# A change to a kernel

A Trainium2 kernel in Tile. Each change is traced through the code before it is run; then its result is given, and at the end why.

## The inputs

From the reference program:

~~~python
kernel_name = 'mk_adj_resnorm_d4_adj_512_239d31'
~~~

The reference program's inputs, by name, type and shape:

~~~text
x: float32 [3327, 512]
adj: int32 [3327, 3327]
L0_gnn_W: float32 [8, 512, 64]
L0_gnn_a1: float32 [8, 64]
L0_gnn_a2: float32 [8, 64]
L1_gnn_W_self: float32 [512, 512]
L1_gnn_b_self: float32 [512]
L1_gnn_W_nb: float32 [512, 512]
L1_gnn_b_nb: float32 [512]
L1_gnn_W_comb: float32 [1024, 512]
L1_gnn_b_comb: float32 [512]
L2_gnn_W_nb: float32 [512, 512]
L2_gnn_b_nb: float32 [512]
L2_gnn_W_line: float32 [512, 512]
L2_gnn_b_line: float32 [512]
L3_gnn_W: float32 [4, 128, 128]
L3_gnn_a: float32 [4, 256]
~~~

## The kernel

This version passes the check below. Parts that the changes do not touch are left out, as marked.

~~~python
from contextlib import ExitStack
import concourse.bass as bass
import concourse.tile as tile
from concourse import mybir
from concourse.masks import make_identity
from concourse._compat import with_exitstack
# ... lines 7 to 12 stand in the diff
U32 = mybir.dt.uint32
I16 = mybir.dt.int16
AF = mybir.ActivationFunctionType
ALU = mybir.AluOpType
AX = mybir.AxisListType
PSUM = bass.MemoryType.PSUM
DRAM = bass.MemoryType.DRAM
P = 128
# ... lines 21 to 26 left out
def general_path(
    ctx: ExitStack,
# ... lines 29 to 40 left out
    l2_w_nb: bass.AP,
    l2_b_nb: bass.AP,
    l2_w_line: bass.AP,
# ... lines 44 to 47 left out
):
    nc = tc.nc
    N, D = x.shape
    NB = (N + P - 1) // P
    NP = NB * P
    LAST = N - (NB - 1) * P
    DC = D // P
    def row(src, n, rows=P):
        return bass.AP(tensor=src.tensor, offset=src.offset, ap=[[0, rows], [1, n]])
    const = ctx.enter_context(tc.tile_pool(name="const", bufs=1))
    dram = ctx.enter_context(tc.tile_pool(name="dram", bufs=1, space=DRAM))
    ident = const.tile([P, P], F32, name="ident")
    make_identity(nc, ident)
    ident_b = const.tile([P, P], BF16, name="ident_b")
    nc.vector.tensor_copy(ident_b, ident)
# ... lines 63 to 72 left out
    if LAST < P:
# ... lines 74 to 103 left out
    def layernorm_store(fin, y, b, dst):
        st = fin.tile([P, 6], F32, name="st")
        nc.vector.bn_stats(st, y)
        mv = fin.tile([P, 2], F32, name="mv")
        nc.vector.bn_aggr(mv, st)
        rs = fin.tile([P, 1], F32, name="rs")
# ... lines 110 to 118 left out
    def columns_to_rows(ps, pool, dst, cols, n):
        for c0 in range(0, n, P):
            k = min(P, n - c0)
            pt = ps.tile([P, P], F32, name="pt_rows", tag="tr")
# ... lines 123 to 126 left out
    def gat(lname, src, dst, H, OUT, load_weights, first):
        FUSED = OUT < P
        M = OUT + 1 if FUSED else OUT
        HM = H * M
        with ExitStack() as lay:
            keep = lay.enter_context(tc.tile_pool(name=lname + "keep", bufs=1))
# ... lines 133 to 143 left out
            with tc.tile_pool(name=lname + "pw", bufs=1) as wp, \
                    tc.tile_pool(name=lname + "px", bufs=3) as xp, \
                    tc.tile_pool(name=lname + "pp", bufs=2, space=PSUM) as ps:
# ... lines 147 to 153 left out
                for b in range(NB):
                    xb = xp.tile([P, D], F32, name="xb")
                    load_block(xb, src, b)
                    pt = ps.tile([P, DC, P], F32, name="pt")
                    for c in range(DC):
                        nc.tensor.transpose(pt[:, c, :], xb[:, c * P:(c + 1) * P], ident)
                    xt = xp.tile([P, DC, P], F32, name="xt")
# ... lines 161 to 178 left out
            with ExitStack() as pa:
                one = pa.enter_context(tc.tile_pool(name=lname + "a1", bufs=1))
                two = pa.enter_context(tc.tile_pool(name=lname + "a2", bufs=2))
# ... lines 182 to 216 left out
            with tc.tile_pool(name=lname + "s", bufs=2) as sp, \
                    tc.tile_pool(name=lname + "sp", bufs=2, space=PSUM) as ps:
# ... lines 219 to 232 left out
            with ExitStack() as pm:
                one = pm.enter_context(tc.tile_pool(name=lname + "m1", bufs=1))
                two = pm.enter_context(tc.tile_pool(name=lname + "m2", bufs=2))
# ... lines 236 to 243 left out
                with tc.tile_pool(name=lname + "cp", bufs=1, space=PSUM) as ps:
# ... lines 245 to 252 left out
                G = 512 // M
                for b0, nb in chunks(7):
                    W = nb * P
# ... lines 256 to 261 left out
                    for h in range(H):
                        ur = two.tile([P, 2, 7 * P], F32, name="ur")
                        for s in range(2):
                            r0 = (h * 2 + s) * NB + b0
                            nc.sync.dma_start(ur[:, s, :W], row(uv_d[r0:r0 + nb, :], W))
                        acc = ps.tile([P, 2, 512], F32, name="acc")
# ... lines 268 to 301 left out
                        for q0 in range(0, nb, G):
                            n = min(G, nb - q0)
                            pt = ps.tile([P, G, M], F32, name="pt", tag="tr")
# ... lines 305 to 322 left out
    def aggregate(lname, src, dst, edge, rrow, load_weights, dense):
        with ExitStack() as lay:
            one = lay.enter_context(tc.tile_pool(name=lname + "1", bufs=1))
            two = lay.enter_context(tc.tile_pool(name=lname + "2", bufs=2))
            three = lay.enter_context(tc.tile_pool(name=lname + "3", bufs=3))
            fin = lay.enter_context(tc.tile_pool(name=lname + "f", bufs=2))
            pa = lay.enter_context(tc.tile_pool(name=lname + "pa", bufs=1, space=PSUM))
            ps = lay.enter_context(tc.tile_pool(name=lname + "ps", bufs=2, space=PSUM))
            weights = load_weights(one, two, ps)
# ... lines 332 to 334 left out
            for b0, nb in chunks(4):
                W = nb * P
# ... lines 337 to 340 left out
                acc = pa.tile([P, DC, 512], F32, name="acc")
# ... lines 342 to 348 left out
                at = two.tile([P, DC, 4 * P], F32, name="at")
                for c in range(DC):
                    nc.vector.tensor_mul(at[:, c, :W], acc[:, c, :W], rr[:, :W])
                xt = two.tile([P, DC, 4 * P], F32, name="xt")
                for c in range(DC):
                    pt = ps.tile([P, 512], F32, name="pt")
# ... lines 355 to 358 left out
    def transposed_weight(one, two, ps, src, name):
        wt = one.tile([P, DC, D], F32, name=name)
        raw = two.tile([P, DC, D], F32, name="raw", bufs=1)
        nc.sync.dma_start(raw, src.rearrange("(c p) d -> p c d", p=P))
        for c in range(DC):
            pt = ps.tile([P, 512], F32, name="pt")
# ... lines 365 to 368 left out
    def l0_weights(wp, xp):
        H, _, OUT = l0_w.shape
# ... lines 371 to 374 left out
        for s, src in enumerate((l0_a1, l0_a2)):
# ... lines 376 to 380 left out
    def l1_weights(one, two, ps):
        ws = one.tile([P, DC, D], F32, name="ws")
        nc.sync.dma_start(ws, l1_w_self.rearrange("(c p) o -> p c o", p=P))
        wn = one.tile([P, DC, D], F32, name="wn")
        nc.sync.dma_start(wn, l1_w_nb.rearrange("(c p) o -> p c o", p=P))
        wc = one.tile([P, 2 * DC, D], F32, name="wc")
# ... lines 387 to 394 left out
    def l1_dense(one, fin, ps, weights, b0, nb, at, xt, xr, dst):
        ws, wn, wc, bc, bs = weights
        W = nb * P
        comb = one.tile([P, 2 * DC, 4 * P], F32, name="comb")
        for s, (w, v) in enumerate(((ws, xt), (wn, at))):
            for o in range(DC):
                pt = ps.tile([P, 512], F32, name="pt")
# ... lines 402 to 405 left out
        for q in range(nb):
            po = ps.tile([P, D], F32, name="po")
            for c in range(2 * DC):
                nc.tensor.matmul(po, comb[:, c, q * P:(q + 1) * P], wc[:, c, :],
# ... lines 410 to 417 left out
    def l2_weights(one, two, ps):
        wn = transposed_weight(one, two, ps, l2_w_nb, "wn")
        wl = transposed_weight(one, two, ps, l2_w_line, "wl")
# ... lines 421 to 424 left out
        return wn, wl, bn, bl
    def l2_dense(one, fin, ps, weights, b0, nb, at, xt, xr, dst):
        wn, wl, bn, bl = weights
        for q in range(nb):
            z = []
            for name, w, bias, v in (("xj", wn, bn, at), ("xi", wl, bl, xt)):
# ... lines 431 to 435 left out
                nc.vector.tensor_add(zz, po, bias)
                nc.vector.scalar_tensor_tensor(zz, zz, SAGE_ALPHA, zz, ALU.mult, ALU.max)
                z.append(zz)
            y = fin.tile([P, D], F32, name="e")
            nc.vector.scalar_tensor_tensor(y, z[0], nonempty[:, b0 + q:b0 + q + 1], z[1], ALU.mult, ALU.add)
# ... lines 441 to 443 left out
    def l3_weights(wp, xp):
        H, K, OUT = l3_w.shape
        Q = OUT // 4
        raw = wp.tile([P, H, 4, Q], F32, name="raw")
        nc.sync.dma_start(raw.rearrange("p h s q -> p h (s q)"), l3_w.rearrange("h p o -> p h o"))
        neg = wp.tile([P, H, 4, Q], F32, name="neg")
        nc.vector.tensor_scalar(neg, raw, -1.0, None, ALU.mult)
        w = wp.tile([P, DC, H, OUT], F32, name="w")
        r, i, j, k = range(4)
        table = (((raw, r), (raw, i), (raw, j), (raw, k)),
                 ((neg, i), (raw, r), (raw, k), (neg, j)),
                 ((neg, j), (neg, k), (raw, r), (raw, i)),
                 ((neg, k), (raw, j), (neg, i), (raw, r)))
        for c in range(4):
            for s in range(4):
                part, at = table[c][s]
                nc.vector.tensor_copy(w[:, c, :, s * Q:(s + 1) * Q], part[:, :, at, :])
        a = wp.tile([P, 2, H, OUT], F32, name="a")
# ... lines 462 to 465 left out
    gat("l3", xs_d[2], out, l3_w.shape[0], l3_w.shape[2], l3_weights, False)
HEAVY = ((0, 9, 14, 120, 9, 3), (9, 18, 14, 120, 9, 3), (18, 27, 14, 120, 9, 3))
CAPS = (0, 19, 15, 13, 11, 10, 10, 9, 9, 8, 8, 7, 7, 7, 7, 7, 6, 6, 6, 6, 6, 6, 6, 6, 5, 5)
SLOTS = (0, 48, 40, 40, 32, 32, 32, 32, 32) + (24,) * 17
# ... lines 470 to 479 stand in the diff
        self.cuts, self.L, self.K, self.rounds, self.at = cuts, L, K, rounds, at
        self.idx = pool.tile([P, L], U32, name=f"idx{name}")
        self.dst = pool.tile([P, L], BF16, name=f"dst{name}")
        self.nmid = pool.tile([P, 1], F32, name=f"nmid{name}")
class Banks:
    def __init__(self, rest, **pools):
        self.rest, self.pools, self.shared = rest, pools, {}
    def tile(self, *args, **kw):
        tag = kw.pop("tag", kw["name"])
# ... lines 489 to 503 stand in the diff
    def __init__(self):
        self.live = []
    def add(self, stages):
        self.live.append(stages)
    def step(self):
        for stages in list(self.live):
            if next(stages, self) is self:
                self.live.remove(stages)
    def drain(self, between=lambda: None):
        while self.live:
            self.step()
            between()
@with_exitstack
def sparse_path(ctx, tc, flag_i, x, adj, l0_w, l0_a1, l0_a2, l1_w_self, l1_b_self, l1_w_nb, l1_b_nb,
                l1_w_comb, l1_b_comb, l2_w_nb, l2_b_nb, l2_w_line, l2_b_line, l3_w, l3_a, out):
    nc = tc.nc
    N, D = x.shape
    NB = (N + P - 1) // P
    NP = NB * P
    LAST = N - (NB - 1) * P
    DC = D // P
    HW = NP // 2
    assert LAST == P - 1 and NB % 2 == 0
    def row(src, n, rows=P):
        return bass.AP(tensor=src.tensor, offset=src.offset, ap=[[0, rows], [1, n]])
    def pool_in(lay, name, bufs=1, **kw):
        return lay.enter_context(tc.tile_pool(name=name, bufs=bufs, reuse_waits="tile", **kw))
    const = pool_in(ctx, "s_const")
    dram = ctx.enter_context(tc.tile_pool(name="s_dram", bufs=1, space=DRAM))
    keep = pool_in(ctx, "s_keep")
    lists = []
    for b in range(NB):
        parts = HEAVY if b == 0 else ((0, SEGMENTS[b], CAPS[b], SLOTS[b], SEGMENTS[b], 1),)
        total = parts[-1][1]
        lists.append([])
        for q, (s0, s1, L, K, n, rounds) in enumerate(parts):
            cuts = [int(NP * ((s0 + (s1 - s0) * s / n) / total) ** 2) // 2 * 2 for s in range(n + 1)]
            cuts = [c for i, c in enumerate(cuts) if i in (0, n) or c >= 8 * rounds]
            lists[b].append(EdgeList(keep, f"{b}_{q}", cuts, L, K, rounds, sum(map(len, lists)) - 0))
# ... lines 543 to 555 left out
    def iota(name, n, dtype, step, base, mult, pool=const):
        t = pool.tile([P, n], dtype, name=name)
        nc.gpsimd.iota(t, pattern=[[step, n]], base=base, channel_multiplier=mult,
                       allow_small_or_imprecise_dtypes=True)
        return t
    ident = const.tile([P, P], F32, name="s_ident")
    make_identity(nc, ident)
    ones = const.tile([P, P], F32, name="s_ones")
    nc.gpsimd.memset(ones, 1.0)
    place = iota("place", LMAX * P, I16, 1, 0, 0)
# ... lines 566 to 572 left out
    before = const.tile([P, P], F32, name="before")
# ... lines 574 to 577 left out
    step = const.tile([P, P], F32, name="step")
# ... lines 579 to 584 left out
    H0, _, OUT0 = l0_w.shape
    H3, _, OUT3 = l3_w.shape
    ROWS = N + 2
    t0_d = dram.tile([ROWS, H0 * (OUT0 + 2)], F32, name="t0_d")
    t1_d = dram.tile([ROWS, 3 * D], BF16, name="t1_d")
    z1_d = dram.tile([NP, D], F32, name="z1_d")
    t2_d = dram.tile([ROWS, 3 * D], BF16, name="t2_d")
    t3_d = dram.tile([ROWS, H3 * (OUT3 + 2)], F32, name="t3_d")
    def rows_of(b):
        return [(0, P)] if b < NB - 1 else [(0, 112), (112, LAST)]
    def store(dst_d, b, t, shift=0):
        for p0, p1 in rows_of(b):
            nc.sync.dma_start(dst_d[shift + b * P + p0:shift + b * P + p1, :], t[p0:p1])
    def load(t, src_d, b):
        if b == NB - 1:
            nc.gpsimd.memset(t[96:P, :], 0.0)
        for p0, p1 in rows_of(b):
            nc.sync.dma_start(t[p0:p1], src_d[b * P + p0:b * P + p1, :])
    def transposed(pool, ps, src, xsum=None, b=0):
        pt = ps.tile([P, DC, P], F32, name="pt", tag="tr")
        for c in range(DC):
            nc.tensor.transpose(pt[:, c, :], src[:, c * P:(c + 1) * P], ident)
        xt = pool.tile([P, DC, P], F32, name="xt")
        if xsum is None:
            nc.scalar.copy(xt, pt)
            return xt
        n = LAST if b == NB - 1 else P
        for c in range(DC):
            nc.scalar.activation(xt[:, c, :n], pt[:, c, :n], AF.Identity, accum_out=xsum[:, c, b:b + 1])
        if n < P:
            nc.scalar.copy(xt[:, :, n:], pt[:, :, n:])
        return xt
    def times(ps, xt, w):
        po = ps.tile([P, D], F32, name="po")
        for c in range(DC):
            nc.tensor.matmul(po, xt[:, c, :], w[:, c], start=c == 0, stop=c == DC - 1)
        return po
    def moments(fin, y):
        st = fin.tile([P, 6], F32, name="st")
        nc.vector.bn_stats(st, y)
        mv = fin.tile([P, 2], F32, name="mv")
        nc.vector.bn_aggr(mv, st)
        return mv
    def rstd(fin, mv):
        for _ in range(AHEAD):
            yield
        rs = fin.tile([P, 1], F32, name="rs")
        nc.gpsimd.tensor_scalar(rs, mv[:, 1:2], EPS, 1.0, ALU.add, ALU.mult)
        nc.gpsimd.tensor_tensor(rs, rs, mhalf, ALU.pow)
        yield
        return rs
    def root(fin, mv):
        r0 = fin.tile([P, 1], F32, name="r0")
        nc.scalar.activation(r0, mv[:, 1:2], AF.Sqrt, bias=eps)
        yield
        nc.vector.reciprocal(r0, r0)
        rs = fin.tile([P, 1], F32, name="rs")
        nc.vector.scalar_tensor_tensor(rs, mv[:, 1:2], EPS, r0, ALU.add, ALU.mult)
        nc.vector.scalar_tensor_tensor(rs, rs, -0.5, r0, ALU.mult, ALU.mult)
        nc.vector.scalar_tensor_tensor(rs, rs, 1.5, r0, ALU.add, ALU.mult)
        return rs
    def pieces(t3, t, src=None):
        src = t if src is None else src
        nc.scalar.copy(t3[:, 0], src)
        yield
        nc.vector.tensor_sub(t, src, t3[:, 0])
        yield
        nc.scalar.copy(t3[:, 1], t)
        yield
# ... lines 654 to 659 stand in the diff
            nc.gpsimd.memset(ab[1][:, HW - 1:], 0)
        def fetch(b):
            ab = abs_[b % len(abs_)]
            for s in range(2):
# ... lines 664 to 669 left out
        def masks(b, ab):
            ms = []
            for s in range(2):
                m = m0[:, s * HW:(s + 1) * HW] if b == 0 else big.tile([P, HW], BF16, name="m", bufs=2)
                nc.scalar.activation(m, ab[s], AF.Sign, accum_out=half[:, s, b:b + 1])
                ms.append(m)
# ... lines 676 to 678 left out
        for b in range(NB):
            ab = fetch(b + 1) if b + 1 < NB else None
            val = big.tile([P, NP], U16, name="val")
# ... lines 682 to 684 left out
            if many:
                nc.vector.tensor_add(deg[:, b:b + 1], half[:, 0, b:b + 1], half[:, 1, b:b + 1])
                lone = mid.tile([P, 1], F32, name="lone")
                nc.vector.tensor_scalar(lone, deg[:, b:b + 1], 0.0, None, ALU.is_equal)
            for q, l in enumerate(lists[b]):
                L, K, cuts, rounds, a = l.L, l.K, l.cuts, l.rounds, l.at
# ... lines 691 to 695 left out
                cand = mid.tile([P, n, 8], F32, name="cand")
                for s in range(len(cuts) - 1):
# ... lines 698 to 703 left out
                    if s == (len(cuts) - 1) // 2:
                        if q == 0 and ab is not None:
# ... lines 706 to 708 left out
                sl = mid.tile([P, K + 1], F32, name="sl")
# ... lines 710 to 715 left out
                some = mid.tile([P, K], F32, name="some")
# ... lines 717 to 736 left out
                W = K + 2
                G = min(SPAN, 512 // W)
# ... lines 739 to 763 left out
    def groups():
        for b in range(NB):
            at = 0
            for l in lists[b]:
                n = -(-l.L // GROUP)
                c0 = 0
# ... lines 770 to 783 left out
    def select(pool, which, c0, g, dtype=F32, s=None):
# ... lines 785 to 789 left out
    class Gat:
        def __init__(self, name, table, H, OUT, w, wa, k):
            self.table, self.H, self.OUT, self.w, self.wa, self.k = table, H, OUT, w, wa, k
            self.M = OUT + 2
            self.fall = keep.tile([P, 3 * H, NB], F32, name=name + "fall")
            self.own = keep.tile([P, 3, 2 * H, NB], BF16, name=name + "own")
            self.xsum = keep.tile([P, DC, NB], F32, name=name + "xsum")
# ... lines 797 to 802 left out
        def write(self, b, pool, pw, pf):
            H, OUT = self.H, self.OUT
            tb = pool.tile([P, H, self.M], F32, name="tg")
# ... lines 806 to 811 left out
        def finish(self, pool, ps):
            H, OUT = self.H, self.OUT
# ... lines 814 to 822 left out
            pt = ps.tile([P, DC, P], F32, name="ptm", tag="tr")
            nc.tensor.transpose(pt[:2 * H, 0, :], mx, ident)
            mc = pool.tile([2 * H, 1], F32, name="mc")
            nc.vector.tensor_reduce(mc, pt[:2 * H, 0, :], AX.X, ALU.max)
            dg = pool.tile([2 * H, 2 * H], F32, name="dgm")
            nc.vector.tensor_scalar(dg, ident[:2 * H, :2 * H], mc, None, ALU.mult)
            pb = ps.tile([P, 512], F32, name="pb", tag="tr")
# ... lines 830 to 833 left out
            nc.vector.tensor_scalar(mean[:, :, OUT + 1], bc[0:1, :H], GAT_ALPHA, None, ALU.mult)
            for r in range(2):
                nc.sync.dma_start(self.table[r:r + 1, :], mean.rearrange("p h m -> p (h m)"))
# ... lines 837 to 839 left out
            nc.vector.scalar_tensor_tensor(sh, sh, GAT_ALPHA, sh, ALU.mult, ALU.max)
# ... lines 841 to 843 left out
            nc.vector.scalar_tensor_tensor(v, f1, GAT_ALPHA, sh, ALU.mult, ALU.subtract)
            for _ in pieces(self.own, self.fall[:, H:, :]):
                pass
            sp = pool.tile([P, H], F32, name="sp")
            nc.vector.tensor_add(sp, bc[:, :H], bc[:, H:])
            mxs = pool.tile([P, 1], F32, name="mxs")
            nc.vector.tensor_reduce(mxs, sp, AX.X, ALU.max)
            nc.vector.tensor_scalar(spread[:, self.k:self.k + 1], mxs, RANGE, None, ALU.is_gt)
        def group(self, item, pools, accs, done, sall=None):
            b, l, c0, g, at = item
            ring, sp, pacc, pone = pools
            H, OUT, M = self.H, self.OUT, self.M
            hh = H // 2
            G = gather(ring, self.table, l, c0, g)
            far = sp.tile([P, GROUP * P], I16, name="far")
            nc.scalar.activation(far[:, :g * P], place[:, c0 * P:(c0 + g) * P], AF.Abs, bias=l.nmid, scale=2.0)
            yield
            have = kept(sall, b, at, g)
            ds = sp.tile([P, GROUP * P], BF16, name="ds")
            nc.vector.tensor_scalar(ds[:, :g * P], far[:, :g * P], dgs[:, l.at:l.at + 1], None, ALU.is_lt)
            yield
            pe = pone.tile([P, GROUP, 2, H], F32, name="pe")
            for c in range(g):
                for k in range(3):
                    nc.tensor.matmul(pe[:, c], ds[:, c * P:(c + 1) * P], self.own[:, k, :, b],
                                     start=k == 0, stop=k == 2)
            yield
            sc = sp.tile([P, GROUP, 2, H], F32, name="sc")
            Gh = G.rearrange("p c (h m) -> p c h m", m=M)
            nc.vector.tensor_tensor(sc[:, :g], pe[:, :g], Gh[:, :, :, OUT:].rearrange("p c h s -> p c s h"), ALU.add)
            nc.vector.tensor_tensor(sc[:, :g, 0], sc[:, :g, 0], sc[:, :g, 1], ALU.max)
            w = pone.tile([P, GROUP, H], F32, name="w")
            nc.scalar.activation(w[:, :g], sc[:, :g, 0], AF.Exp)
            nc.scalar.activation(Gh[:, :, :, OUT], sc[:, :g, 0], AF.Exp)
            if have is None:
# ... lines 879 to 885 stand in the diff
                                 w[:, :g].rearrange("p c (h o) -> p (c h) o", o=1).to_broadcast([P, g * H, OUT]))
            yield
            if at == 0:
                accs[b] = [pacc.tile([P, hh, M], F32, name="acc") for s in range(2)]
            for c in range(g):
                for s in range(2):
                    nc.tensor.matmul(accs[b][s], S[:, c, :], G[:, c, s * hh * M:(s + 1) * hh * M],
                                     start=at + c == 0, stop=at + c == chunks_of[b] - 1)
            ring.done()
            if at + g == chunks_of[b]:
                done(b, accs.pop(b))
        def summed(self, fin, acc, xb):
            H, OUT = self.H, self.OUT
# ... lines 899 to 901 left out
            for s in range(2):
                nc.vector.tensor_scalar(rden[:, s], acc[s][:, :, OUT:OUT + 1], 1e-30, None, ALU.max)
            nc.vector.reciprocal(rden, rden)
            for s in range(2):
                nc.vector.tensor_mul(h[:, s], acc[s][:, :, :OUT], rden[:, s].to_broadcast([P, hh, OUT]))
# ... lines 907 to 912 left out
            mv = moments(fin, e)
            rs = yield from rstd(fin, mv)
            return e, mv, rs
# ... lines 916 to 919 left out
                nc.vector.tensor_mul(pr, w[:, c], a[:, s])
                nc.vector.tensor_reduce(wa[:, c, s * H:(s + 1) * H], pr, AX.X, ALU.add)
    wpool = pool_in(ctx, "s_w")
    bias1 = wpool.tile([P, D], F32, name="bias1")
# ... lines 924 to 950 stand in the diff
        g0 = Gat("g0", t0_d, H0, OUT0, w0, wa0, 0)
        next(made)
        score_weights(wa0, xp, w0, a0, H0, OUT0)
        def projection(b):
            load(xres[b], x, b)
            yield
            xt = transposed(xp, ps, xres[b], g0.xsum, b)
            yield
            pw, pf = g0.products(ps, xt)
# ... lines 960 to 966 stand in the diff
            bs = wp.tile([P, 2 * DC, 1], F32, name="bs")
            with nc.allow_non_contiguous_dma(reason="two small biases"):
                nc.sync.dma_start(bs[:, :DC, 0], l1_b_self.rearrange("(c p) -> p c", p=P))
                nc.sync.dma_start(bs[:, DC:, 0], l1_b_nb.rearrange("(c p) -> p c", p=P))
            for s, (src, o) in enumerate(((l1_w_self, wx), (l1_w_nb, wn))):
                for i in range(DC):
                    raw = xp.tile([P, D], F32, name="raw")
                    nc.sync.dma_start(raw, src[i * P:(i + 1) * P, :])
                    yield
                    rt = transposed(xp, ps, raw)
                    yield
                    po = times(ps, rt, wc[:, s * DC:(s + 1) * DC, :])
                    nc.scalar.copy(o[:, i, :], po)
            pb = ps.tile([P, D], F32, name="po")
            for k in range(2 * DC):
                bb = wp.tile([P, P], F32, name="bb", bufs=2)
                nc.vector.tensor_copy(bb, bs[:, k].to_broadcast([P, P]))
# ... lines 984 to 997 stand in the diff
                    nc.vector.scalar_tensor_tensor(m0, so_far, KEEP, m0, ALU.is_le, ALU.mult)
                for c0 in range(0, NB, 8):
                    g = min(8, NB - c0)
                    yield
                    pt = banks.tile([P, 8, P], BF16, name="lp")
                    for c in range(g):
                        nc.tensor.transpose(pt[:, c, :], m0[:, (c0 + c) * P:(c0 + c + 1) * P], ident16)
                    nc.scalar.activation(o[:, c0:c0 + g, :], pt[:, :g, :], AF.Identity, saturate=False)
        ready, whole = -1, True
        def more(n=1):
            nonlocal ready, whole
            for k in range(n):
                b = next(made, None)
                whole = b is not None or ready == NB - 1
                ready = ready if b is None else b
        fused = Stages()
        for t in range(NB):
            work.add(projection(t))
            work.step()
# ... lines 1017 to 1020 left out
                fused.add(first_rows())
            fused.step()
        work.drain(more)
        fused.drain(more)
# ... lines 1025 to 1033 stand in the diff
    def layer0(b, acc):
        work.add(layer0_end(b, acc))
    def layer0_end(b, acc):
# ... lines 1037 to 1043 stand in the diff
        t3 = fin.tile([P, 3, D], BF16, name="t3", bufs=2)
# ... lines 1045 to 1054 stand in the diff
            more()
        work.add(g0.group(item, pools, accs, layer0))
# ... lines 1057 to 1063 stand in the diff
    nc.vector.tensor_add(deg, half[:, 0, :], half[:, 1, :])
    nc.vector.tensor_scalar(rdeg, deg, 1.0, None, ALU.max)
# ... lines 1066 to 1086 stand in the diff
            G = gather(ring, table, l, c0, g)
            yield
            S = select(sp, l.dst, c0, g, BF16, kept(sall, b, at, g))
        yield
# ... lines 1091 to 1128 stand in the diff
            y = fin.tile([P, D], F32, name="e")
            nc.vector.scalar_tensor_tensor(y, acc, rdeg[:, b:b + 1], zb, ALU.mult, ALU.add)
            nc.vector.tensor_add(y, y, bias1)
            nc.vector.scalar_tensor_tensor(y, y, 0.0, xres[b], ALU.max, ALU.add)
            mv = moments(fin, y)
            rs = yield from root(fin, mv)
            x2 = xres[b]
            scaled(x2, y, mv, rs)
            yield
            xt = transposed(xts, ps, x2)
            yield
            po = times(ps, xt, wn2)
            yield
# ... lines 1142 to 1182 stand in the diff
        w3 = wp.tile([P, DC, H3, OUT3], F32, name="w3")
        wa3 = wp.tile([P, DC, 2 * H3], F32, name="wa3")
        g3 = Gat("g3", t3_d, H3, OUT3, w3, wa3, 1)
        def score_parts():
            Q = OUT3 // 4
            raw3 = wp.tile([P, H3, 4, Q], F32, name="raw3")
            nc.sync.dma_start(raw3.rearrange("p h s q -> p h (s q)"), l3_w.rearrange("h p o -> p h o"))
            a3 = wp.tile([P, 2, H3, OUT3], F32, name="a3")
            for s in range(2):
# ... lines 1192 to 1197 stand in the diff
                    o, src = w3[:, c, :, s * Q:(s + 1) * Q], raw3[:, :, abs(part), :]
                    if part < 0:
                        nc.scalar.mul(o, src, -1.0)
                    else:
# ... lines 1202 to 1210 stand in the diff
            nc.scalar.mul(y, acc, rnear if b == 0 else rdeg[:, b:b + 1])
            yield
            nc.vector.scalar_tensor_tensor(y, y, SAGE_ALPHA, y, ALU.mult, ALU.max)
            nc.vector.tensor_add(y, y, xres[b])
            mv = moments(fin, y)
            rs = yield from root(fin, mv)
            scaled(xres[b], y, mv, rs)
            yield
            xt = transposed(fin, ps, xres[b], g3.xsum, b)
            yield
# ... lines 1221 to 1244 stand in the diff
            bad = fin.tile([P, 2, NL], F32, name="bad")
            nc.vector.memset(bad, 0.0)
            n0 = len(HEAVY)
            found = fin.tile([P, NB], F32, name="found")
            nc.vector.tensor_copy(found[:, 1:], cnt[:, n0:])
            nc.vector.tensor_reduce(found[:, 0:1], cnt[:, :n0], AX.X, ALU.add)
            nc.vector.tensor_tensor(bad[:, 0, :NB], deg, found, ALU.not_equal)
            nc.vector.tensor_add(bad[:, 1, :], starts, dgs)
            room = fin.tile([P, NL], F32, name="room")
            for ls in lists:
                for l in ls:
                    nc.gpsimd.memset(room[:, l.at:l.at + 1], float(l.L * P))
            yield
            nc.vector.tensor_tensor(bad[:, 1, :], bad[:, 1, :], room, ALU.is_gt)
            tot = fin.tile([P, 2], F32, name="tot")
            nc.vector.tensor_reduce(tot[:, 0:1], bad, AX.XY, ALU.add)
            nc.vector.tensor_reduce(tot[:, 1:2], spread, AX.X, ALU.add)
            nc.vector.tensor_add(tot[:, 0:1], tot[:, 0:1], tot[:, 1:2])
            yield
# ... lines 1264 to 1274 stand in the diff
    pool = ctx.enter_context(tc.tile_pool(name="flagp", bufs=1))
    flag_i = pool.tile([1, 1], I32, name="flag_i")
    sparse_path(tc, flag_i, *args)
    again = nc.values_load(flag_i[0:1, 0:1], min_val=0, max_val=1 << 20)
# ... lines 1279 to 1284 left out
def kernel(**inputs):
# ... lines 1286 to 1292 left out
    for name in _INS:
        a = _np.ascontiguousarray(inputs[name])
        arrays[f"in_{name}_dram"] = a
        args.append(nc.dram_tensor(f"in_{name}_dram", a.shape, _mybir.dt.from_np(a.dtype), kind="ExternalInput").ap())
    for i, (shape, dtype) in enumerate(_OUTS):
        dt = _mybir.dt.from_np(_np.dtype(dtype))
        args.append(nc.dram_tensor(f"out_{i}_dram", shape, dt, kind="ExternalOutput").ap())
# ... lines 1300 to 1304 left out
~~~

## The check

Each version is built for the chip and then run in the instruction-level simulator with its race detector on. The run must end, and the outputs must be finite and agree with the reference within bounds. A version can fail by a data race, a semaphore race, a deadlock, NaN or inf, wrong values, a read of memory that it has not written, or a refusal by the build. The simulator fills memory that was never written with NaN and refuses most reads of bytes that still belong to an earlier tile. Tile gives a tile its slot at its first write; tiles of one tag take their slots in the order in which the code first writes them, while other ready work may be reordered; a deadlock over slots is found when the kernel is built.

## Change 1, to the kernel above

~~~diff
--- before.py
+++ after.py
@@ -7,6 +7,7 @@
 F32 = mybir.dt.float32
 BF16 = mybir.dt.bfloat16
 FP8 = mybir.dt.float8e4
+F32R = mybir.dt.float32r
 I32 = mybir.dt.int32
 I8 = mybir.dt.int8
 U16 = mybir.dt.uint16
@@ -470,10 +471,11 @@
 SEGMENTS = (0, 16, 12, 10, 9, 8, 8, 8, 7, 7, 7, 7, 7, 6, 6, 6, 6, 6, 6, 6, 6, 6, 6, 6, 6, 6)
 GROUP = 4
 SPAN = 10
-LATE = 4
+LATE = 10
 AHEAD = 2
-EARLY = 12
-L0RING = 22
+LATE0 = 16
+RING = 22 * 528
+MORE = 3072
 RANGE = 60.0
 class EdgeList:
     def __init__(self, pool, name, cuts, L, K, rounds, at):
@@ -489,15 +491,17 @@
         tag = self.shared.get(tag, tag)
         return self.pools.get(tag, self.rest).tile(*args, tag=tag, **kw)
 class Ring:
-    def __init__(self, pool, n, width, dtype):
-        self.n, self.at, self.live = n, 0, []
-        self.t = pool.tile([P, n, width], dtype, name="gt")
+    def __init__(self, width, *tiles):
+        self.parts = [t[:, :t.shape[1] // width * width].rearrange("p (n w) -> p n w", w=width) for t in tiles]
+        self.part, self.at, self.live = 0, 0, []
     def take(self, g):
-        at = self.at if self.at + g <= self.n else 0
-        self.at = at + g
-        assert all(at + g <= a or a + n <= at for a, n in self.live)
-        self.live.append((at, g))
-        return self.t[:, at:at + g, :]
+        if self.at + g > self.parts[self.part].shape[1]:
+            self.part, self.at = (self.part + 1) % len(self.parts), 0
+        part, at = self.part, self.at
+        self.at += g
+        assert all(part != q or at + g <= a or a + n <= at for q, a, n in self.live)
+        self.live.append((part, at, g))
+        return self.parts[part][:, at:at + g, :]
     def done(self):
         self.live.pop(0)
 class Stages:
@@ -654,6 +658,10 @@
         nc.vector.tensor_sub(t3[:, 2], t, t3[:, 1])
     def scaled(o, y, mv, rs):
         nc.vector.tensor_scalar(o, y, mv[:, 0:1], rs, ALU.subtract, ALU.mult)
+    def scaled_by_act(o, y, fin, mv, rs):
+        nm = fin.tile([P, 1], F32, name="nm")
+        nc.vector.scalar_tensor_tensor(nm, mv[:, 0:1], -1.0, rs, ALU.mult, ALU.mult)
+        nc.scalar.activation(o, y, AF.Identity, bias=nm, scale=rs)
     def structure(big, mid, ps, m0):
         abs_ = [[big.tile([P, HW], I32, name=f"ab{k}{s}") for s in range(2)] for k in range(1)]
         for ab in abs_:
@@ -879,7 +887,7 @@
                 S = select(sp, l.dst, c0, g)
             else:
                 S = sp.tile([P, GROUP, P], F32, name="sel")
-                nc.scalar.copy(S[:, :g], have)
+                nc.scalar.activation(S[:, :g], have, AF.Identity)
             yield
             Gc = G.rearrange("p c (h m) -> p (c h) m", m=M)
             nc.vector.tensor_mul(Gc[:, :, :OUT], Gc[:, :, :OUT],
@@ -924,27 +932,32 @@
     row0 = wpool.tile([P, NB, P], FP8, name="row0")
     near0 = wpool.tile([P, NB, P], FP8, name="near0")
     xres = [wpool.tile([P, D], F32, name=f"xres{b}") for b in range(NB)]
-    lay = ExitStack()
-    big = pool_in(lay, "l0big")
+    lay, listlay, wxlay = ExitStack(), ExitStack(), ExitStack()
+    rows = pool_in(ctx, "s_rows").tile([P, RING], F32, name="gt")
+    big = pool_in(listlay, "l0big")
+    def lent(n, dtype=F32):
+        nonlocal free
+        at, free = free, free + n * mybir.dt.size(dtype) // 4
+        return rows[:, at:free].bitcast(dtype)
+    free = 0
     code = iota("code", NP, U16, 1, 2, 0, big)
-    mid = pool_in(lay, "l0mid")
-    wlay = pool_in(lay, "l1w")
-    wx = wlay.tile([P, DC, D], F32, name="wx")
-    wn = wlay.tile([P, DC, D], F32, name="wn1")
+    mid = pool_in(listlay, "l0mid")
+    wx = pool_in(wxlay, "l1wx", side="right").tile([P, DC, D], F32, name="wx")
+    wn = pool_in(lay, "l1wn", side="right").tile([P, DC, D], F32, name="wn1")
     work = Stages()
     with ExitStack() as pro:
-        wp = pool_in(pro, "l0pw")
-        xp = pool_in(pro, "l0px", 2)
+        wp = pool_in(pro, "l0pw", side="right")
+        xp = pool_in(pro, "l0px", 2, side="right")
         ps2 = pool_in(pro, "l0pp2", 2, space=PSUM)
         ps1 = pool_in(pro, "l0pp1", 1, space=PSUM)
         ps = Banks(ps1, po=ps2, tr=ps2)
         banks = Banks(ps1, pv=ps2)
-        m0 = wp.tile([P, NP], BF16, name="m0")
+        m0 = lent(NP, BF16)
         made = structure(big, mid, banks, m0)
-        w0 = wp.tile([P, DC, H0, OUT0], F32, name="w0")
+        w0 = lent(DC * D).rearrange("p (c h o) -> p c h o", c=DC, h=H0)
         for c in range(DC):
             nc.sync.dma_start(w0[:, c], l0_w[:, c * P:(c + 1) * P, :].rearrange("h p o -> p h o"))
-        a0 = wp.tile([P, 2, H0, OUT0], F32, name="a0")
+        a0 = lent(2 * D).rearrange("p (s h o) -> p s h o", s=2, h=H0)
         for s, src in enumerate((l0_a1, l0_a2)):
             nc.sync.dma_start(a0[:, s].rearrange("p h o -> p (h o)"), row(src, H0 * OUT0))
         wa0 = wp.tile([P, DC, 2 * H0], F32, name="wa0")
@@ -960,7 +973,7 @@
             yield
             g0.write(b, xp, pw, pf)
         def fused_weights():
-            wc = wp.tile([P, 2 * DC, D], F32, name="wc")
+            wc = lent(2 * DC * D).rearrange("p (c o) -> p c o", o=D)
             nc.sync.dma_start(wc, l1_w_comb.rearrange("(c p) o -> p c o", p=P))
             bc = wp.tile([P, D], F32, name="bcomb")
             nc.sync.dma_start(bc, row(l1_b_comb, D))
@@ -984,14 +997,14 @@
                 nc.tensor.matmul(pb, bb, wc[:, k, :], start=k == 0, stop=k == 2 * DC - 1)
             nc.vector.tensor_add(bias1, pb, bc)
         def first_rows():
-            zero = wp.tile([1, 3 * D], BF16, name="zero")
+            zero = lent(3 * D, BF16)[0:1, :]
             nc.gpsimd.memset(zero, 0.0)
             for r in range(2):
                 nc.sync.dma_start(t1_d[r:r + 1, :], zero)
                 nc.sync.dma_start(t2_d[r:r + 1, :], zero)
             ident16 = wp.tile([P, P], BF16, name="ident16")
             nc.vector.tensor_copy(ident16, ident)
-            so_far = wp.tile([P, NP], I16, name="so_far")
+            so_far = lent(NP, I16)
             nc.vector.tensor_tensor_scan(so_far, m0, m0, 0.0, ALU.add, ALU.bypass)
             for o in (row0, near0):
                 if o is near0:
@@ -1025,9 +1038,9 @@
         g0.finish(xp, ps)
         while not whole:
             more()
-    pools = (Ring(pool_in(lay, "l0g"), L0RING, H0 * (OUT0 + 2), F32), pool_in(lay, "l0s", 2),
+    pools = (Ring(H0 * (OUT0 + 2), rows), pool_in(lay, "l0s", 2, side="right"),
              pool_in(lay, "l0pa", 4, space=PSUM), pool_in(lay, "l0p1", 1, space=PSUM))
-    fin = pool_in(lay, "l0f")
+    fin = pool_in(lay, "l0f", side="right")
     ps = pools[3]
     banks.rest, banks.pools, banks.shared = ps, {}, dict(lp="tr", pv="po")
     accs, xin = {}, {}
@@ -1037,7 +1050,7 @@
         yield
         x1 = xres[b]
         e, mv, rs = yield from g0.summed(fin, acc, x1)
-        scaled(x1, e, mv, rs)
+        scaled_by_act(x1, e, fin, mv, rs)
         xt = transposed(fin, ps, x1)
         yield
         tb = fin.tile([P, D], F32, name="tb", bufs=2)
@@ -1045,10 +1058,25 @@
         for _ in pieces(t3, tb, times(ps, xt, wn)):
             pass
         store(t1_d, b, t3.rearrange("p s d -> p (s d)"), 2)
+        if b >= NB - LATE0:
+            return
         yield
         zb = fin.tile([P, D], F32, name="tb", bufs=2)
         nc.scalar.copy(zb, times(ps, xt, wx))
         store(z1_d, b, zb)
+    wn2 = None
+    def transposed_weights():
+        for src, o in ((l2_w_nb, wn2), (l2_w_line, wl2)):
+            for k in range(DC):
+                raw = rawp.tile([P, D], F32, name="raw")
+                nc.sync.dma_start(raw, src[k * P:(k + 1) * P, :])
+                yield
+                yield
+                pt = ps.tile([P, DC, P], F32, name="pt", tag="tr")
+                for c in range(DC):
+                    nc.tensor.transpose(pt[:, c, :], raw[:, c * P:(c + 1) * P], ident)
+                nc.scalar.copy(o[:, :, k * P:(k + 1) * P], pt)
+    w2lay = ExitStack()
     for item in groups():
         b = item[0]
         while ready < b:
@@ -1057,7 +1085,15 @@
         more()
         work.step()
         more()
-    assert ready == NB - 1
+        if ready == NB - 1 and wn2 is None:
+            listlay.close()
+            extra = pool_in(ctx, "s_more").tile([P, MORE], F32, name="gx")
+            sp = pool_in(ctx, "s_sel", 3)
+            wp = pool_in(w2lay, "l2w")
+            wn2 = wp.tile([P, DC, D], F32, name="wn2")
+            wl2 = wp.tile([P, DC, D], F32, name="wl2")
+            rawp = pool_in(lay, "l2raw", 2)
+            work.add(transposed_weights())
     work.drain()
     lay.close()
     ctx.enter_context(tc.manual_schedule())
@@ -1066,21 +1102,22 @@
     nc.vector.tensor_scalar(rnear, rdeg[:, 0:1], KEEP, None, ALU.min)
     nc.vector.reciprocal(rdeg, rdeg)
     nc.vector.reciprocal(rnear, rnear)
-    def mean_items():
+    def first_items():
         for c0 in range(0, NB, GROUP):
             yield 0, None, c0, min(GROUP, NB - c0), c0
+    def other_items():
         for item in groups():
             if item[0] > 0:
                 yield item
-    def mean_group(item, table, whole0, ring, sp, pacc, accs, done, sall=None):
+    def mean_group(item, table, whole0, done, sall=None):
         b, l, c0, g, at = item
         n = NB if b == 0 else chunks_of[b]
         if b == 0:
             G = ring.take(g)
             for c in range(g):
-                rows = LAST if c0 + c == NB - 1 else P
+                m = LAST if c0 + c == NB - 1 else P
                 r0 = 2 + (c0 + c) * P
-                (nc.gpsimd if c0 < EARLY else nc.sync).dma_start(G[:rows, c, :], table[r0:r0 + rows, :])
+                nc.gpsimd.dma_start(G[:m, c, :], table[r0:r0 + m, :])
             S = whole0[:, c0:c0 + g, :]
             yield
         else:
@@ -1091,38 +1128,38 @@
         if at == 0:
             accs[b] = pacc.tile([P, D], F32, name="acc")
         for c in range(g):
-            rows = LAST if b == 0 and c0 + c == NB - 1 else P
+            m = LAST if b == 0 and c0 + c == NB - 1 else P
             for k in range(3):
-                nc.tensor.matmul(accs[b], S[:rows, c, :], G[:rows, c, k * D:(k + 1) * D],
+                nc.tensor.matmul(accs[b], S[:m, c, :], G[:m, c, k * D:(k + 1) * D],
                                  start=at + c + k == 0, stop=k == 2 and at + c == n - 1)
         ring.done()
         if at + g == n:
             done(b, accs.pop(b))
+    ends = Stages()
+    def both():
+        work.step()
+        ends.step()
+    ring = Ring(3 * D, rows.bitcast(BF16), extra.bitcast(BF16))
+    mlay = ExitStack()
+    pacc = pool_in(mlay, "l1pa", 2, space=PSUM)
+    summed2 = []
     with ExitStack() as lay:
-        ring, sp = Ring(pool_in(lay, "l1g"), 19, 3 * D, BF16), pool_in(lay, "l1s", 3)
         fin = pool_in(lay, "l1f", 2)
-        wp = pool_in(lay, "l2w")
-        wn2 = wp.tile([P, DC, D], F32, name="wn2")
-        wl2 = wp.tile([P, DC, D], F32, name="wl2")
+        wp = pool_in(lay, "l2b")
         bn = wp.tile([P, D], F32, name="bn")
         nc.sync.dma_start(bn, row(l2_b_nb, D))
         bl = wp.tile([P, D], F32, name="bl")
         nc.sync.dma_start(bl, row(l2_b_line, D))
-        pacc, ps = pool_in(lay, "l1pa", 2, space=PSUM), pool_in(lay, "l1ps", 2, space=PSUM)
-        xts = pool_in(lay, "l1xt", LATE + 2)
-        late = []
-        def transposed_weights():
-            for src, o in ((l2_w_nb, wn2), (l2_w_line, wl2)):
-                for k in range(DC):
-                    raw = fin.tile([P, D], F32, name="raw")
-                    nc.sync.dma_start(raw, src[k * P:(k + 1) * P, :])
-                    yield
-                    pt = ps.tile([P, DC, P], F32, name="pt", tag="tr")
-                    for c in range(DC):
-                        nc.tensor.transpose(pt[:, c, :], raw[:, c * P:(c + 1) * P], ident)
-                    nc.scalar.copy(o[:, :, k * P:(k + 1) * P], pt)
-        def layer1(b, acc):
-            work.add(layer1_end(b, acc))
+        ps = pool_in(lay, "l1ps", 2, space=PSUM)
+        xts = pool_in(lay, "l1xt", 4)
+        early, late, stored = list(range(NB - LATE0, NB)), [], set()
+        def self_part(b):
+            yield
+            xt = transposed(xts, ps, xres[b])
+            yield
+            zb = fin.tile([P, D], F32, name="tb")
+            nc.scalar.copy(zb, times(ps, xt, wx))
+            store(z1_d, b, zb)
         def layer1_end(b, acc):
             yield
             zb = xin.pop(b)
@@ -1142,41 +1179,48 @@
             tb = fin.tile([P, D], F32, name="tb")
             nc.vector.tensor_add(tb, po, bn)
             t3 = fin.tile([P, 3, D], BF16, name="t3")
-            own = own_part(b, xt)
             if b < NB - LATE:
-                work.add(own)
+                ends.add(own_part(b, xt))
             else:
-                late.append(own)
+                late.append(b)
             yield from pieces(t3, tb)
             store(t2_d, b, t3.rearrange("p s d -> p (s d)"), 2)
-        def own_part(b, xt):
-            yield
+            stored.add(b)
+        def own_part(b, xt=None):
+            yield
+            if xt is None:
+                xt = transposed(xts, ps, xres[b])
+                yield
             po = times(ps, xt, wl2)
             yield
             xi = fin.tile([P, D], F32, name="xi")
             nc.vector.tensor_add(xi, po, bl)
             nc.vector.scalar_tensor_tensor(xi, xi, SAGE_ALPHA, xi, ALU.mult, ALU.max)
             nc.vector.tensor_add(xres[b], xi, xres[b])
-        work.add(transposed_weights())
-        for item in mean_items():
-            b, at = item[0], item[4]
-            if at == 0:
-                xin[b] = fin.tile([P, D], F32, name="zb", bufs=3)
-                load(xin[b], z1_d, b)
-            work.add(mean_group(item, t1_d, row0, ring, sp, pacc, accs, layer1))
-            work.step()
-        while work.live:
-            work.step()
-            if late and len(late) + len(work.live) < LATE + 2:
-                work.add(late.pop(0))
-        for own in late:
-            work.add(own)
-        work.drain()
+        for items in (first_items(), other_items()):
+            for item in items:
+                b, at = item[0], item[4]
+                if at == 0:
+                    assert b not in early
+                    xin[b] = fin.tile([P, D], F32, name="zb", bufs=3)
+                    load(xin[b], z1_d, b)
+                work.add(mean_group(item, t1_d, row0, lambda b, acc: ends.add(layer1_end(b, acc))))
+                if early:
+                    ends.add(self_part(early.pop(0)))
+                both()
+        items = list(first_items())
+        while items or late or work.live or ends.live:
+            if items and all(k in stored for k in range(items[0][2], items[0][2] + items[0][3])):
+                work.add(mean_group(items.pop(0), t2_d, near0, lambda b, acc: summed2.append((b, acc))))
+            if late and len(items) < 7:
+                ends.add(own_part(late.pop(0)))
+            both()
+    w2lay.close()
+    wxlay.close()
     sall = pool_in(ctx, "s_all").tile([P, first[NB], P], FP8, name="sall")
     with ExitStack() as lay:
-        ring, sp = Ring(pool_in(lay, "l2g"), 20, 3 * D, BF16), pool_in(lay, "l2s", 3)
         fin = pool_in(lay, "l2f", 2)
-        pacc, ps2 = pool_in(lay, "l2pa", 2, space=PSUM), pool_in(lay, "l2p2", 2, space=PSUM)
+        ps2 = pool_in(lay, "l2p2", 2, space=PSUM)
         ps1 = pool_in(lay, "l2p1", 1, space=PSUM)
         ps = Banks(ps1, po=ps2)
         wp = pool_in(lay, "l3w")
@@ -1192,6 +1236,7 @@
                 nc.sync.dma_start(a3[:, s], bass.AP(tensor=l3_a.tensor, offset=l3_a.offset + s * OUT3,
                                                     ap=[[0, P], [2 * OUT3, H3], [1, OUT3]]))
             yield
+            yield
             for c, parts in enumerate(((0, 1, 2, 3), (-1, 0, 3, -2), (-2, -3, 0, 1), (-3, 2, -1, 0))):
                 yield
                 for s, part in enumerate(parts):
@@ -1202,9 +1247,8 @@
                         nc.vector.tensor_copy(o, src)
             yield
             score_weights(wa3, wp, w3, a3, H3, OUT3)
-        work.add(score_parts())
-        def layer2(b, acc):
-            work.add(layer2_end(b, acc))
+        weights = score_parts()
+        ends.add(weights)
         def layer2_end(b, acc):
             yield
             y = fin.tile([P, D], F32, name="e")
@@ -1221,24 +1265,27 @@
             pw, pf = g3.products(ps, xt)
             yield
             g3.write(b, fin, pw, pf)
-        for item in mean_items():
-            work.add(mean_group(item, t2_d, near0, ring, sp, pacc, accs, layer2, sall))
-            work.step()
-        work.drain()
+        for item in other_items():
+            work.add(mean_group(item, t2_d, near0, lambda b, acc: ends.add(layer2_end(b, acc)), sall))
+            both()
+            if summed2 and weights not in ends.live:
+                ends.add(layer2_end(*summed2.pop()))
+        while work.live or ends.live:
+            both()
+        assert not summed2
         g3.finish(fin, ps)
+    mlay.close()
     with ExitStack() as lay:
-        pools = (Ring(pool_in(lay, "l3g"), 28, H3 * (OUT3 + 2), F32), pool_in(lay, "l3s", 3),
+        pools = (Ring(H3 * (OUT3 + 2), rows, extra), pool_in(lay, "l3s", 3),
                  pool_in(lay, "l3pa", 4, space=PSUM), pool_in(lay, "l3p1", 2, space=PSUM))
         fin = pool_in(lay, "l3f", 2)
         def layer3(b, acc):
-            work.add(layer3_end(b, acc))
+            ends.add(layer3_end(b, acc))
         def layer3_end(b, acc):
             yield
             e, mv, rs = yield from g3.summed(fin, acc, xres[b])
             o = fin.tile([P, D], F32, name="o")
-            nm = fin.tile([P, 1], F32, name="nm")
-            nc.vector.scalar_tensor_tensor(nm, mv[:, 0:1], -1.0, rs, ALU.mult, ALU.mult)
-            nc.scalar.activation(o, e, AF.Identity, bias=nm, scale=rs)
+            scaled_by_act(o, e, fin, mv, rs)
             store(out, b, o)
         def verdict():
             yield
@@ -1264,11 +1311,12 @@
             pt = pools[3].tile([P, GROUP, 2, H3], F32, name="pe")
             nc.tensor.matmul(pt[0:1, 0, 0, 0:1], tot[:, 0:1], ones[:, 0:1], start=True, stop=True)
             nc.vector.tensor_copy(flag_i, pt[0:1, 0, 0, 0:1])
-        work.add(verdict())
+        ends.add(verdict())
         for item in groups():
             work.add(g3.group(item, pools, accs, layer3, sall))
-            work.step()
-        work.drain()
+            both()
+        while work.live or ends.live:
+            both()
 @with_exitstack
 def kernel_body(ctx: ExitStack, tc: tile.TileContext, *args):
     nc = tc.nc
~~~

### Trace

1. Hunks in order.
   - `F32R` is added and never used.
   - Constants: `LATE=10`, `LATE0=16`, `RING=22*528`, `MORE=3072`.
   - `Ring` now works over several tile views.
   - `scaled_by_act` is new, and `copy` becomes an Identity activation.
   - `rows` is one long-lived tile, and the prologue borrows parts of it by `lent` (m0, w0, a0, wc, zero, so_far). Several pools move to `side="right"`.
   - Layer 0 skips z1 for blocks of 10 and above. l2 weights are transposed inside layer 0, after `listlay.close()`.
   - Layer 1 has `work` and `ends`, `self_part`, late `own_part`, and block 0's layer-2 sum from `t2_d`.
   - `pacc` spans layers 1 and 2, and layer 3's ring uses `rows` and `extra`.

2. Sizes. 26 caps give NB=26 and NP=3328. Width 528 fits H0=8, OUT0=64, so D=512 and DC=4. Lent words: 1664, 2048, 1024, 4096, 768, 1664, in all 11264. `RING` is 11616, so the slices fit and are disjoint.

3. Does anything read a lent slice after the layer-0 ring takes it? `m0` is used by `masks` only as block 0 and by `first_rows`. Both drains and `while not whole: more()` put the prologue's end at a block boundary, past block 0. `w0` is read in `projection`, which is drained. Ring writes into the same tile are ordered behind these accesses by Tile's tracking. Lines 676-678 and 682-684 are left out, so other uses of `m0` cannot be ruled out there.

4. Stack order of the pools. Left: s_rows, l0big, l0mid; `listlay.close()` pops the last two, then s_more, s_sel, l2w, l2raw are pushed. `lay.close()` removes l2raw from the left and l0f, l0s, l1wn from the right. Only l1wx stays there, and `wxlay` closes it later. l1f, l2b and l1xt leave before `w2lay.close()`. Every close is last in, first out.

5. Space. The prologue trades 45056 borrowed bytes for a 46464-byte tile that formerly came only later. At the swap, s_more 12288, s_sel about 3072, l2w 16384 and raw 4096 make about 35.8 KB. The closed pools held code 6656, ab 13312, m 13312 and val 6656, 39936 bytes, plus mid. It fits there. Layer 3 has 58752 ring bytes against 58240 before, plus s_sel. The full total cannot be formed.

6. Ring asserts.
   - Layer 1, width 1536 bf16: rows gives 15 slots, extra 4. Groups of 4 go to 0, 4, 8, then extra 0, then rows 0. A group takes at step t and is done at t+2, older ones stepping first, so one other is live, at most 8 slots in all. No overlap.
   - Layer 3: 22 and 5 slots, five yields, four others live, at most 16 slots. A lap uses at least 19+2 slots, and for full groups 20+4. The assert holds.
   - Layer 0 keeps its 22 slots.

7. Is z1 read before it is written? `early` is 10..25, one popped per item; 16 items reach into block 3 (7 for block 0, 5 for block 1, 4 for block 2). Each `self_part` stores two steps after its add. `load(xin[10], ...)` comes much later, and blocks 0..9 were stored in layer 0. `xres[b]` is still layer 0's output when `self_part` transposes it, because `layer1_end(b)` for b≥10 comes after. Closed.

8. Is `xts` with 4 slots enough? Block 0's `layer1_end` makes its xt at step 11, and `own_part` last reads it at step 15. Meanwhile self parts 10, 11, 12, 13 each make one, each read one step later. At most three are live. A strictly rotating slot choice would make self part 13's xt wait for a PE read that stands behind self part 13's own matmul. Tile however allocates from a pool of free slots at first write, and a free one exists. The same question for `tb`, 2 slots: block 0's lives 13..16, while self parts cycle through the other slot, held only by a store. Closed under the free-pool rule; this is the place with least margin.

9. The `t2_d` reads in layer 1 are issued only if all their blocks are in `stored`, which is filled after `store(t2_d, ...)`. The first two rows are not used by block 0 (`r0 = 2 + ...`). The loop cannot spin forever: `ends` always advances the missing blocks. Late `own_part` retransposes `xres[b]`, which still holds x2, and finishes before layer 2 adds to it.

10. `pacc` with 2 banks, one held by `summed2` into layer 2. The weights generator stops at step 7, block 0's `layer2_end` starts at step 8 and reads its sum at step 9. Block 1's sum is first written at step 2 and finished at step 6, with its read `nc.scalar.mul` in `ends` at step 7. Block 2's first matmul is in `work` of step 7, printed just before that read, with both slots taken. Is this a cycle? PE waits for the ACT read of block 1's sum; that read needs only PE work already issued, and nothing ahead of it on ACT needs block 2's matmul. PE stalls briefly and continues. Block 3's first write is at step 11, with block 0's sum read at step 9. No cycle.

11. `w3` is complete by step 7, before block 1's products at step 11. PSUM in layer 1: pacc 2, po 2, tr 2, six banks. In layer 0, transposed_weights reuses tag `tr`, so no bank is added. The late phase holds at most two `po` tiles.

12. Operands. `scaled_by_act` gives per-partition fp32 scale and bias from SBUF to ACT, computing scale*in+bias, which equals (y-mean)*rs. Identity on FP8 input with F32 output is a read of SBUF. `zero` is a one-partition slice, memset before its DMA. `wn2`, `rawp`, `sp` and `extra` are all bound in the branch, which must run by the last block since `ready` is forced up to b.

13. Does `listlay.close()` come before any remaining use of `mid` or `big`? `ready == NB-1` follows the generator's yield for the last block. What, if anything, comes after that yield is left out; the printed definition of `whole` treats it as complete.

14. Weighing: no certain fault appears. The riskiest new accesses are the mixed-lifetime slots of step 8, closed by free-slot allocation, and the held `acc` of step 10, closed by ACT's read not depending on the waiting matmul. A slot deadlock would be the likeliest miss, then space. The forecast is a pass.

Verdict before the run: it passes the check (chance of passing: 70 in 100).

### Result

The version passed the check. It also gave the right result on a Trainium2 chip.

## Why change 1 passed

A near version read memory that it had not written, or went out of bounds:

~~~text
RuntimeError: Attempt to read data for sbuf tensor wa3_10975 (id: 1517) accessed memory that's potentially conflicting with
  - xt_10894 (line 611, id: 1508)
~~~

From that version to this one:

~~~diff
--- before.py
+++ after.py
@@ -1248,5 +1248,6 @@
             yield
             score_weights(wa3, wp, w3, a3, H3, OUT3)
-        ends.add(score_parts())
+        weights = score_parts()
+        ends.add(weights)
         def layer2_end(b, acc):
             yield
@@ -1268,5 +1269,5 @@
             work.add(mean_group(item, t2_d, near0, lambda b, acc: ends.add(layer2_end(b, acc)), sall))
             both()
-            if summed2 and len(ends.live) < 2:
+            if summed2 and weights not in ends.live:
                 ends.add(layer2_end(*summed2.pop()))
         while work.live or ends.live:
~~~

The tightest place is the start of block 0's layer-2 end. Its sum is finished in layer 1 and waits in `summed2`, so `layer2_end` could run before `score_parts` has written `w3` and, by `score_weights(wa3, wp, w3, a3, H3, OUT3)`, `wa3`. That end calls `g3.products(ps, xt)`, which takes no weights as arguments and so uses those held by `Gat`. For a read of SBUF, Tile derives a data dependency only on writes already traced; a read traced before the write finds no writer.

The line that keeps the order is `if summed2 and weights not in ends.live:`. `step` removes a generator only once it has run out, and `score_weights` is its last call, so every write of `wa3` is traced before the end is even added.

The near version tested `len(ends.live) < 2`. With only the weights generator live the count is 1, so the end joined early and overtook the remaining yields. Its message fits: a read of `wa3_10975` met bytes still belonging to `xt_10894`, an earlier tile made in `transposed`. `wa3` had no write, hence no slot, at that read. The message does not name the reading instruction; `products` is likely. The rule comes from the code and the message together.

The trace in hindsight. Step 11 touches the deciding order: weights complete by step 7. It rightly names "block 1's products at step 11" as the first use: block 0's end, started at step 8 behind the guard, reaches `products` only at step 13. But it never quotes the guard. With the near version's gate, block 0's end would start at step 1 and reach `products` at step 6, one step before `score_weights` runs. Step 10 had both facts ("Block 0's `layer2_end` starts at step 8"). The riskiest access was named elsewhere.

Of step 5's ring figures, 46464 + 12288 is 58752, and the old layer-3 ring's 28 × 520 × 4 is 58240. Its "m 13312" is false: `m` is `[P, HW]` in BF16 with `bufs=2`, so 2 × 1664 × 2 = 6656 bytes. The closed tags named there then sum to 33280, not 39936, which is below the 35840 newly taken, so "It fits there" does not follow without the size of `mid`. Step 7's "reach into block 3" is also false by its own count: 7 + 5 + 4 is 16, so the items end with block 2; its conclusion is not affected. Step 8 rests on free-slot allocation, a guess for these pools; the pass settles that no slot deadlock arose. Steps 3 and 13 rest on left-out lines of `structure`; the pass settles them, and the space doubt of step 5.

To carry over. When a change lets a consumer be added beside a generator that still writes its weights, check that every such write is traced before the consumer's first read, as a gate that tests that generator's completion ensures and a count of live stages need not, because a read traced before its write finds no writer to wait for.
